# A change to a kernel

A Trainium2 kernel in raw Bass. Each change is traced through the code before it is run; then its result is given, and at the end why.

## The inputs

From the reference program:

~~~python
kernel_name = 'mk_flamingo_gated_d2_seqx_r8_44a6c0'
~~~

The reference program's inputs, by name, type and shape:

~~~text
x: float32 [8, 56, 256]
ctx_2048: float32 [8, 1500, 256]
mask_BxSx4224_bf0: bool [8, 56, 528]
g_xattn: float32 [2]
g_ffn: float32 [2]
L0_xattn_Wq: float32 [256, 256]
L0_xattn_bq: float32 [256]
L0_xattn_Wkv: float32 [256, 512]
L0_xattn_bkv: float32 [512]
L0_xattn_Wp: float32 [256, 256]
L0_xattn_bp: float32 [256]
L0_ffn_kernel: float32 [256, 256]
L0_ffn_bias: float32 [256]
L1_xattn_wq: float32 [256, 256]
L1_xattn_wk: float32 [256, 256]
L1_xattn_wv: float32 [256, 256]
L1_xattn_wo: float32 [256, 256]
L1_ffn_w_gating: float32 [2, 256, 1024]
L1_ffn_w_linear: float32 [1024, 256]
~~~

## The kernel

This version passes the check below. Parts that the changes do not touch are left out, as marked.

~~~python
import math
from contextlib import ExitStack
import concourse.bass as bass
from concourse import mybir
ALU = mybir.AluOpType
ACT = mybir.ActivationFunctionType
F32 = mybir.dt.float32
BF16 = mybir.dt.bfloat16
I16 = mybir.dt.int16
I32 = mybir.dt.int32
AX_X = mybir.AxisListType.X
AX_XY = mybir.AxisListType.XY
B, S, D = 8, 56, 256
# ... lines 14 to 17 left out
ALLK = B * KEYS
KT = 125
NKT = ALLK // KT
CH = 500
NCH = ALLK // CH
GR = 1000
NG = ALLK // GR
KPC = CH // KT
KPG = GR // KT
PAIRS = HEADS // 2
TPP = 2 * ROWS // 128
NT = PAIRS * TPP
# ... lines 30 to 41 left out
class Steps:
    def __init__(self, eng, sem):
        self.eng, self.sem, self.n = eng, sem, 0
    def __call__(self, ins):
        self.n += 1
        ins.then_inc(self.sem, 1)
        self.eng.wait_ge(self.sem, self.n)
def per_row(ap, n):
    p, k = ap.shape
    return ap.unsqueeze(2).to_broadcast([p, k, n])
def build(nc, x, ctx, g_xattn, g_ffn, Wq, bq, Wkv, bkv, Wp, bp, ffn_k, ffn_b,
          wq1, wk1, wv1, wo1, w_gating, w_linear, out, debug=None):
    kT_dram = nc.dram_tensor("kT_split", (3, D, ALLK), BF16).ap()
    ctxT_dram = nc.dram_tensor("ctxT", (2, 128, ALLK), F32).ap()
# ... lines 56 to 59 left out
    ctx_rows = ctx.rearrange("b k d -> (b k) d")
    with ExitStack() as whole:
        def tensor(scope, name, shape, dt):
            return scope.enter_context(nc.sbuf_tensor(name, shape, dt))
        def psum(scope, name, shape, dt):
            return scope.enter_context(nc.psum_tensor(name, shape, dt))
        def sem(scope, name):
            return scope.enter_context(nc.semaphore(name))
# ... lines 68 to 74 left out
        sums = tensor(whole, "sums", [128, NT, NCH], F32)
        v_int = tensor(whole, "v_int", [128, NKT * D], BF16)
        v_int3 = v_int[:, :].rearrange("p (t d) -> p t d", d=D)
        with ExitStack() as c:
# ... lines 79 to 96 left out
            ident_ready, ident_zero = sem(c, "ident_ready"), sem(c, "ident_zero")
            x_loaded, wq_loaded, steps1 = sem(c, "x_loaded"), sem(c, "wq_loaded"), sem(c, "steps1")
            var_ready, std_ready, xn_ready = sem(c, "var_ready"), sem(c, "std_ready"), sem(c, "xn_ready")
            xT_ready, xT_copied, q_ready = sem(c, "xT_ready"), sem(c, "xT_copied"), sem(c, "q_ready")
            qi_ready, qT_ready, qT_copied = sem(c, "qi_ready"), sem(c, "qT_ready"), sem(c, "qT_copied")
            qT_stored, sq_stored, sq_loaded = sem(c, "qT_stored"), sem(c, "sq_stored"), sem(c, "sq_loaded")
            sqT_ready, sqT_copied, sqr_ready = sem(c, "sqT_ready"), sem(c, "sqT_copied"), sem(c, "sqr_ready")
# ... lines 104 to 116 left out
                sp.wait_ge(qT_stored, 16)
            @block.gpsimd
            def _(pool):
                for i, m in enumerate((identf, identb)):
                    nc.gpsimd.memset(m[:, :], 1.0).then_inc(ident_zero, 1)
                    pool.wait_ge(ident_zero, i + 1)
                    nc.gpsimd.affine_select(out=m[:, :], in_=m[:, :], compare_op=ALU.is_equal, fill=0.0, base=0,
                                            pattern=[[-1, 128]], channel_multiplier=1).then_inc(ident_ready, 1)
            @block.vector
            def _(dve):
                step = Steps(dve, steps1)
                dve.wait_ge(x_loaded, 16)
                step(nc.vector.tensor_reduce(st[:, 0, :], x_sb[:, :, :], AX_X, ALU.add))
                step(nc.vector.tensor_scalar(st[:, 1, :], st[:, 0, :], 1.0 / D, None, ALU.mult))
                step(nc.vector.tensor_tensor(xc[:, :, :], x_sb[:, :, :], per_row(st[:, 1, :], D), ALU.subtract))
                step(nc.vector.tensor_tensor(xs[:, :, :], xc[:, :, :], xc[:, :, :], ALU.mult))
                step(nc.vector.tensor_reduce(st[:, 2, :], xs[:, :, :], AX_X, ALU.add))
                nc.vector.tensor_scalar(st[:, 3, :], st[:, 2, :], 1.0 / D, EPS, ALU.mult, ALU.add).then_inc(var_ready, 1)
                dve.wait_ge(std_ready, 1)
                step(nc.vector.reciprocal(st[:, 5, :], st[:, 4, :]))
                nc.vector.tensor_tensor(xs[:, :, :], xc[:, :, :], per_row(st[:, 5, :], D), ALU.mult).then_inc(xn_ready, 1)
                dve.wait_ge(wq_loaded, 32)
                dve.wait_ge(q_ready, 1)
                step(nc.vector.tensor_tensor(q[:, :, :], q_ps[0:RT, :].rearrange("p (j d) -> p j d", d=D),
                                             bq_bc[:, :].unsqueeze(1).to_broadcast([RT, NRT, D]), ALU.add))
                q_heads = q[:, :, :].rearrange("p j (h e) -> p (j h) e", e=HD)
                step(nc.vector.tensor_reduce(am[:, 0, :], q_heads, AX_X, ALU.max, apply_absolute_value=True))
                step(nc.vector.tensor_scalar(am[:, 1, :], am[:, 0, :], 0.25 / 127.0, 1e-8, ALU.mult, ALU.max))
                step(nc.vector.reciprocal(am[:, 2, :], am[:, 1, :]))
                step(nc.vector.tensor_scalar(am[:, 0, :], am[:, 2, :], 0.25, None, ALU.mult))
                step(nc.vector.tensor_tensor(qi16[:, :, :].rearrange("p j (h e) -> p (j h) e", e=HD), q_heads,
                                             per_row(am[:, 0, :], HD), ALU.mult))
                nc.vector.tensor_copy(qi[:, :, :], qi16[:, :, :]).then_inc(qi_ready, 1)
                dve.wait_ge(sqT_ready, 1)
                nc.vector.tensor_copy(sqT[:, :], s_ps[0:HEADS, 0:ROWS]).then_inc(sqT_copied, 1)
                dve.wait_ge(sqr_ready, 1)
                step(nc.vector.tensor_copy(sq_tile[:, :], s_ps2[:, 0:NT]))
                step(nc.vector.tensor_scalar(sq_neg[:, :], sq_tile[:, :], -1.0, None, ALU.mult))
            @block.scalar
            def _(act):
                act.wait_ge(var_ready, 1)
                nc.scalar.activation(st[:, 4, :], st[:, 3, :], ACT.Sqrt).then_inc(std_ready, 1)
                act.wait_ge(xT_ready, 1)
                nc.scalar.activation(xnT[:, :, :], xT_ps[:, :, 0:ROWS], ACT.Copy).then_inc(xT_copied, 1)
                act.wait_ge(qT_ready, 1)
                nc.scalar.activation(qT[:, :, :], qT_ps[:, :, 0:ROWS], ACT.Copy).then_inc(qT_copied, 1)
            @block.tensor
            def _(pe):
                pe.wait_ge(ident_ready, 2)
                pe.wait_ge(xn_ready, 1)
                for h in range(2):
                    for j in range(NRT):
                        m = pe.transpose(xT_ps[:, h, j * RT:(j + 1) * RT], xs[:, j, h * 128:(h + 1) * 128], identf[0:RT, 0:RT])
                m.then_inc(xT_ready, 1)
                pe.wait_ge(xT_copied, 1)
                pe.wait_ge(wq_loaded, 32)
                for j in range(NRT):
                    for h in range(2):
                        m = pe.matmul(q_ps[0:RT, j * D:(j + 1) * D], xnT[:, h, j * RT:(j + 1) * RT], wq[:, h, :],
                                      start=(h == 0), stop=(h == 1))
                m.then_inc(q_ready, 1)
                pe.wait_ge(qi_ready, 1)
                for j in range(NRT):
                    m = pe.transpose(s_ps[0:HEADS, j * RT:(j + 1) * RT], am[:, 1, j * HEADS:(j + 1) * HEADS], identf[0:RT, 0:RT])
                m.then_inc(sqT_ready, 1)
                for h in range(2):
                    for j in range(NRT):
                        m = pe.transpose(qT_ps[:, h, j * RT:(j + 1) * RT], qi[:, j, h * 128:(h + 1) * 128], identb[0:RT, 0:RT])
                m.then_inc(qT_ready, 1)
                pe.wait_ge(sq_loaded, 16)
                pe.transpose(s_ps2[:, 0:NT], sq_rows[:, :], identf[0:NT, 0:NT]).then_inc(sqr_ready, 1)
        with ExitStack() as c:
            v_f32 = tensor(c, "v_f32", [KT, NKT, D], F32)
# ... lines 190 to 195 stand in the diff
                view = v_int[:, space[0]:space[0] + words]
                space[0] += words
                return view if dt == BF16 else view.bitcast(dt)
            ctx_in = [stage(KPC * D, F32)[0:KT, :].rearrange("p (j d) -> p j d", d=D) for _ in range(2)]
            ctxT = [stage(2 * CH, F32).rearrange("p (c k) -> p c k", c=2) for _ in range(2)]
            kf = [stage(KPC * D, F32)[0:KT, :] for _ in range(2)]
            kq = stage(KPC * D, I16)[0:KT, :]
            k1, k2, k3 = ([stage(2 * CH, BF16).rearrange("p (c k) -> p c k", c=2) for _ in range(2)] for _ in range(3))
            r1 = [stage(2 * CH, F32).rearrange("p (c k) -> p c k", c=2) for _ in range(2)]
            xT_ps = psum(c, "cT_ps", [128, 2, 512], F32)
            kv_ps = psum(c, "kv_ps", [128, 4, 512], F32)
            kT_ps = psum(c, "kT_ps", [128, 2, 512], F32)
# ... lines 208 to 217 stand in the diff
            def loop(eng, body):
                body(0, 0, 0, first=True)
                with eng.Fori(0, NCH // 2 - 1) as i:
                    body(2 * i + 1, 1, i)
                    body(2 * i + 2, 0, i + 1)
                body(NCH - 1, 1, NCH // 2 - 1, last=True)
            @block.sync
# ... lines 225 to 254 stand in the diff
                    pe.wait_ge(ctx_loaded[b], 16 * (r + 1))
                    if not (isinstance(n, int) and n == 0):
                        pe.wait_ge(cT_copied, n)
                    for h in range(2):
                        for j in range(KPC):
                            m = pe.transpose(xT_ps[:, h, j * KT:(j + 1) * KT], ctx_in[b][:, j, h * 128:(h + 1) * 128],
                                             identf[0:KT, 0:KT])
                    m.then_inc(cT_ready, 1)
                def turn_keys(n, b):
                    pe.wait_ge(kd_ready, n + 1)
                    if not (isinstance(n, int) and n == 0):
                        pe.wait_ge(r1_ready, n)
                    for h in range(2):
                        for j in range(KPC):
                            m = pe.transpose(kT_ps[:, h, j * KT:(j + 1) * KT], kf[b][:, j * D + h * 128:j * D + (h + 1) * 128],
                                             identf[0:KT, 0:KT])
                    m.then_inc(kT_ready, 1)
                pe.wait_ge(wkv_loaded, 32)
                turn(0, 0, 0)
                def body(n, b, r, first=False, last=False):
# ... lines 275 to 287 stand in the diff
                turn_keys(NCH - 1, 1)
            @block.scalar
            def _(act):
                def body(n, b, r, first=False):
# ... lines 292 to 301 stand in the diff
                        act.wait_ge(k_stored[b], KDMA * r)
                    nc.scalar.activation(k1[b], kT_ps[:, :, 0:CH], ACT.Copy).then_inc(k1_ready, 1)
                    act.wait_ge(r1_ready, n + 1)
                    nc.scalar.activation(k2[b], r1[b], ACT.Copy).then_inc(k2_ready, 1)
                body(0, 0, 0, first=True)
                body(1, 1, 0)
                with act.Fori(1, NCH // 2) as i:
# ... lines 309 to 314 stand in the diff
                    pool.wait_ge(k2_ready, n + 1)
# ... lines 316 to 341 stand in the diff
                    nc.vector.tensor_reduce(ks[:, 0, :], heads, AX_X, ALU.max, apply_absolute_value=True).then_inc(steps2, 1)
                    dve.wait_ge(steps2, done + 1)
                    nc.vector.tensor_scalar(ks[:, 1, :], ks[:, 0, :], 1.0 / 127.0, 1e-8, ALU.mult, ALU.max).then_inc(steps2, 1)
                    dve.wait_ge(steps2, done + 2)
                    nc.vector.reciprocal(ks[:, 2, :], ks[:, 1, :]).then_inc(steps2, 1)
                    dve.wait_ge(steps2, done + 3)
                    nc.vector.tensor_tensor(qheads, heads, per_row(ks[:, 2, :], HD), ALU.mult).then_inc(steps2, 1)
                    dve.wait_ge(steps2, done + 4)
                    nc.vector.tensor_tensor(heads, qheads, per_row(ks[:, 1, :], HD), ALU.mult).then_inc(kd_ready, 1)
                def remainder(n, b):
                    dve.wait_ge(k1_ready, n + 1)
# ... lines 353 to 358 stand in the diff
                    project(n, b)
                    if not first:
                        remainder(n - 1, 1 - b)
                body(0, 0, first=True)
                body(1, 1)
                with dve.Fori(1, NCH // 2) as i:
                    body(2 * i, 0)
                    body(2 * i + 1, 1)
                remainder(NCH - 1, 1)
            streaming.close()
            vm = tensor(c, "vm", [KT, D], F32)
            vc = tensor(c, "vc", [128, 3, 2], F32)
            vb = tensor(c, "vb", [128, 2, 2, 128], F32)
            rsv_bc = tensor(c, "rsv_bc", [128, D], F32)
            names = ("vmax_ready", "vmT_ready", "vb_ready", "bc_ready", "steps2b")
            vmax_ready, vmT_ready, vb_ready, bc_ready, steps2b = (sem(c, n) for n in names)
            with nc.Block() as block:
# ... lines 376 to 383 stand in the diff
                    step(nc.vector.reciprocal(vc[:, 2, :], vc[:, 1, :]))
                    nc.vector.tensor_copy(vb[:, :, :, :], vc[:, 1:3, :].unsqueeze(3).to_broadcast([128, 2, 2, 128])) \
                        .then_inc(vb_ready, 1)
                    dve.wait_ge(bc_ready, 1)
                    nc.vector.tensor_copy(sv_bc[:, :], kv_ps[:, 0, 0:D]).then_inc(steps2b, 1)
                    step.n += 1
                    step(nc.vector.tensor_copy(rsv_bc[:, :], kv_ps[:, 1, 0:D]))
                    v_rounded = v_int[0:KT, :].bitcast(I16)
                    step(nc.vector.tensor_tensor(v_rounded.rearrange("p (t d) -> p t d", d=D), v_f32[:, :, :],
                                                 rsv_bc[0:KT, :].unsqueeze(1).to_broadcast([KT, NKT, D]), ALU.mult))
                    step(nc.vector.tensor_copy(v_int[0:KT, :], v_rounded))
                @block.tensor
                def _(pe):
                    pe.wait_ge(vmax_ready, 1)
                    for h in range(2):
                        m = pe.transpose(xT_ps[:, h, 0:KT], vm[:, h * 128:(h + 1) * 128], identf[0:KT, 0:KT])
                    m.then_inc(vmT_ready, 1)
                    pe.wait_ge(vb_ready, 1)
                    for k in range(2):
                        for h in range(2):
                            m = pe.matmul(kv_ps[:, k, h * 128:(h + 1) * 128], vb[:, k, h, :], identf[:, :], start=True, stop=True)
                    m.then_inc(bc_ready, 1)
        with ExitStack() as c:
            keys = [tensor(c, f"keys{i}", [128, ALLK], BF16) for i in range(2)]
            q_stat = tensor(c, "q_stat", [128, PAIRS, 2 * ROWS], BF16)
            probs = tensor(c, "probs", [128, P_RING, GR], I16)
            probsT = tensor(c, "probsT", [128, PT_RING, KPG * 128], BF16)
            mx = tensor(c, "mx", [128, NCH], F32)
            m_tile = tensor(c, "m_tile", [128, NT], F32)
            nbias = tensor(c, "nbias", [128, NT], F32)
            x_ps = [psum(c, f"x_ps{i}", [128, 512], F32) for i in range(X_RING)]
            m_ps = [psum(c, f"m_ps{i}", [128, 512], F32) for i in range(M_RING)]
            t_ps = [psum(c, f"t_ps{i}", [128, KPG * 128], BF16) for i in range(T_RING)]
            o_ps = psum(c, "o_ps", [128, 512], F32)
            names = ("pads_zero", "q_loaded", "keys_loaded0", "keys_loaded1", "scores_ready", "probs_ready", "mscores_ready",
                     "max_ready", "max_done", "bias_ready", "turned", "copied_act", "copied_dve", "av_done", "o_copied")
            (pads_zero, q_loaded, keys_loaded0, keys_loaded1, scores_ready, probs_ready, mscores_ready,
             max_ready, max_done, bias_ready, turned, copied_act, copied_dve, av_done, o_copied) = (sem(c, n) for n in names)
            keys_loaded = (keys_loaded0, keys_loaded1)
            block3 = ExitStack()
            block = block3.enter_context(nc.Block())
            def tiles(eng, body):
                for pair in range(PAIRS):
                    body(pair * TPP, pair, 0)
                    with eng.Fori(1, TPP - 1) as t:
                        body(pair * TPP + t, pair, t)
                    body(pair * TPP + TPP - 1, pair, TPP - 1)
            @block.sync
            def _(sp):
                def load_keys(pair):
                    for hh in range(2):
                        for s in range(3):
                            r = 64 * hh + HD * s
                            h = 2 * pair + hh
                            sp.dma_start(keys[pair % 2][r:r + HD, :], kT_dram[s, HD * h:HD * (h + 1), :]) \
                                .then_inc(keys_loaded[pair % 2], 16)
                sp.wait_ge(pads_zero, 3)
                load_keys(0)
                q_src = qT_dram.rearrange("(g hh d) r -> hh d g r", hh=2, d=HD)
                for hh in range(2):
                    for s in range(3):
                        r = 64 * hh + HD * s
                        sp.dma_start(q_stat[r:r + HD, :, hh * ROWS:(hh + 1) * ROWS], q_src[hh]).then_inc(q_loaded, 16)
                load_keys(1)
                for pair in range(2, PAIRS):
                    sp.wait_ge(scores_ready, NCH * TPP * (pair - 1))
                    load_keys(pair)
            @block.gpsimd
            def _(pool):
                for t in (keys[0][:, :], q_stat[:, :, :], keys[1][:, :]):
                    nc.gpsimd.memset(t.bitcast(F32) if len(t.shape) == 2 else t.rearrange("p a b -> p (a b)").bitcast(F32), 0.0) \
                        .then_inc(pads_zero, 1)
            @block.tensor
            def _(pe):
                q_flat = q_stat[:, :, :].rearrange("p a b -> p (a b)")
                def max_scores(n, k, pair):
                    if not (isinstance(n, int) and n == 0 and k < M_RING):
                        pe.wait_ge(max_ready, NCH * n + (k - M_RING + 1))
                    if k == 0:
                        pe.wait_ge(keys_loaded[pair % 2], 96 * (pair // 2 + 1))
                    pe.matmul(m_ps[k % M_RING][:, 0:CH], q_flat[:, bass.ds(n * 128, 128)],
                              keys[pair % 2][:, k * CH:(k + 1) * CH], start=True, stop=True).then_inc(mscores_ready, 1)
                def scores(n, k, pair):
                    if not (isinstance(n, int) and n == 0 and k < X_RING):
                        pe.wait_ge(probs_ready, NCH * n + (k - X_RING + 1))
                    pe.matmul(x_ps[k % X_RING][:, 0:CH], q_flat[:, bass.ds(n * 128, 128)],
                              keys[pair % 2][:, k * CH:(k + 1) * CH], start=True, stop=True).then_inc(scores_ready, 1)
                def turn(n, g):
                    pe.wait_ge(probs_ready, NCH * n + 2 * g + 2)
                    if not (isinstance(n, int) and n == 0 and g < T_RING):
                        wait_copied(n, g - T_RING)
                    for k in range(KPG):
                        m = pe.transpose(t_ps[g % T_RING][0:KT, k * 128:(k + 1) * 128],
                                         probs[:, g % P_RING, k * KT:(k + 1) * KT].bitcast(BF16), identb[:, :])
# ... lines 478 to 484 left out
                def weigh(n, g, pair):
                    wait_copied(n, g)
                    if g == 0 and not (isinstance(n, int) and n == 0):
                        pe.wait_ge(o_copied, n)
                    for k in range(KPG):
                        m = pe.matmul(o_ps[:, 0:PP], probsT[0:KT, g % PT_RING, k * 128:(k + 1) * 128],
                                      v_int3[0:KT, g * KPG + k, pair * PP:(pair + 1) * PP],
# ... lines 492 to 494 left out
                for k in range(NCH):
                    max_scores(0, k, 0)
                def body(n, pair, t):
                    first = isinstance(t, int) and t == 0
                    last = isinstance(t, int) and t == TPP - 1
                    start = first and pair == 0
                    for g in range(NG):
                        for k in (2 * g, 2 * g + 1):
                            scores(n, k, pair)
                        if not (last and pair == PAIRS - 1):
                            for k in (2 * g, 2 * g + 1):
                                max_scores(n + 1, k, pair + 1 if last else pair)
                        if g >= 1:
                            turn(n, g - 1)
                        elif not start:
                            turn(n - 1, NG - 1)
                        if g >= 2:
                            weigh(n, g - 2, pair)
                        elif not start:
                            weigh(n - 1, NG - 2 + g, pair - 1 if first else pair)
                tiles(pe, body)
# ... lines 516 to 518 left out
            def copy_turned(eng, by_act, n, g):
                eng.wait_ge(turned, NG * n + g + 1)
                if not (isinstance(n, int) and n == 0 and g < PT_RING):
                    eng.wait_ge(av_done, NG * n + g - PT_RING + 1)
                dst, src = probsT[0:KT, g % PT_RING, :], t_ps[g % T_RING][0:KT, :].bitcast(I16)
                if by_act:
                    nc.scalar.activation(dst, src, ACT.Copy).then_inc(copied_act, 1)
# ... lines 526 to 528 left out
            def _(act):
                def body(n, pair, t):
                    start = isinstance(n, int) and n == 0
                    for g in range(NG):
                        for k in (2 * g, 2 * g + 1):
                            act.wait_ge(scores_ready, NCH * n + k + 1)
                            if k == 0:
                                act.wait_ge(bias_ready, n + 1)
                            if k % 2 == 0 and not (start and g < P_RING):
                                act.wait_ge(turned, NG * n + g - P_RING + 1)
                            nc.scalar.activation(probs[:, g % P_RING, (k % 2) * CH:(k % 2 + 1) * CH], x_ps[k % X_RING][:, 0:CH],
                                                 ACT.Exp, bias=nbias[:, bass.ds(n, 1)], scale=sq_tile[:, bass.ds(n, 1)],
                                                 accum_out=sums[:, bass.ds(n, 1), k:k + 1].rearrange("p a b -> p (a b)")) \
                                .then_inc(probs_ready, 1)
                        if g >= 1 and act_evacuates(g - 1):
                            copy_turned(act, True, n, g - 1)
                assert not act_evacuates(NG - 1)
                tiles(act, body)
            @block.vector
            def _(dve):
                def largest(n, k):
                    if k == 0 and not (isinstance(n, int) and n == 0):
                        dve.wait_ge(bias_ready, n)
                    dve.wait_ge(mscores_ready, NCH * n + k + 1)
                    nc.vector.tensor_reduce(mx[:, k:k + 1], m_ps[k % M_RING][:, 0:CH], AX_X, ALU.max).then_inc(max_ready, 1)
                def bias(n):
                    dve.wait_ge(max_ready, NCH * n + NCH)
                    nc.vector.tensor_reduce(m_tile[:, bass.ds(n, 1)], mx[:, :], AX_X, ALU.max).then_inc(max_done, 1)
                    dve.wait_ge(max_done, n + 1)
                    nc.vector.tensor_scalar(nbias[:, bass.ds(n, 1)], m_tile[:, bass.ds(n, 1)], sq_neg[:, bass.ds(n, 1)], LN255,
                                            ALU.mult, ALU.add).then_inc(bias_ready, 1)
                def copy_out(n):
                    dve.wait_ge(av_done, NG * n + NG)
                    nc.vector.tensor_copy(o_sb[:, bass.ds(n, 1), :], o_ps[:, 0:PP].unsqueeze(1)).then_inc(o_copied, 1)
                for k in range(NCH):
                    largest(0, k)
                bias(0)
                def body(n, pair, t):
                    start = isinstance(n, int) and n == 0
                    last = isinstance(n, int) and n == NT - 1
                    for g in range(NG):
                        if not last:
                            for k in (2 * g, 2 * g + 1):
                                largest(n + 1, k)
                        if g == 0 and not start:
                            copy_turned(dve, False, n - 1, NG - 1)
                        if g == 2 and not start:
                            copy_out(n - 1)
                        if g >= 1 and not act_evacuates(g - 1):
                            copy_turned(dve, False, n, g - 1)
                    if not last:
                        bias(n + 1)
                tiles(dve, body)
# ... lines 582 to 584 left out
        with ExitStack() as c:
# ... lines 586 to 608 left out
            def fp8(step, out_ap, src, tmp_m, tmp_t):
                step(nc.vector.tensor_scalar(tmp_m.bitcast(I32), src.bitcast(I32), 0x7F800000, None, ALU.bitwise_and))
                step(nc.vector.tensor_scalar(tmp_m, tmp_m, 2.0 ** -6, 1.5 * 2.0 ** 20, ALU.max, ALU.mult))
                step(nc.vector.tensor_tensor(tmp_t, src, tmp_m, ALU.add))
                step(nc.vector.tensor_tensor(tmp_t, tmp_t, tmp_m, ALU.subtract))
                step(nc.vector.tensor_scalar(tmp_m, tmp_t, 3.4e38 / 460.0, 0.0, ALU.mult, ALU.mult))
                return nc.vector.tensor_tensor(out_ap, tmp_t, tmp_m, ALU.add)
            with ExitStack() as cw:
# ... lines 617 to 622 left out
                (k_in_loaded, w_in_loaded, g_in_loaded, fb_loaded, wg_in_loaded, wl_in_loaded, kT_ready,
                 k_rb_ready, k_back_ready, kb_ready, sf_ready, wT_ready, wT_copied, steps4w, asteps4w) = (sem(cw, n) for n in names)
# ... lines 625 to 627 left out
                def _(sp):
                    sp.dma_start(k_in[:, :, :], ffn_k.rearrange("(c p) n -> p c n", p=128)).then_inc(k_in_loaded, 16)
                    for k, w in enumerate((wq1, wk1, wv1, wo1)):
# ... lines 631 to 642 left out
                def _(dve):
                    step = Steps(dve, steps4w)
                    dve.wait_ge(kT_ready, 1)
                    step(nc.vector.tensor_copy(kTf[:, :, :], banks[0][:, :].rearrange("p (f d) -> p f d", d=D)))
                    step(nc.vector.tensor_reduce(kst[:, 0, :], kTf[:, :, :], AX_X, ALU.max, apply_absolute_value=True))
                    step(nc.vector.tensor_scalar(kst[:, 1, :], kst[:, 0, :], 1.0 / 127.0, 1e-30, ALU.mult, ALU.max))
                    step(nc.vector.reciprocal(kst[:, 2, :], kst[:, 1, :]))
                    nc.vector.tensor_copy(kb[:, :, :], kst[:, 1, :].unsqueeze(2).to_broadcast([128, 2, 128])).then_inc(kb_ready, 1)
# ... lines 651 to 657 left out
                    step(nc.vector.tensor_reduce(fst[:, 0:1], fb_bc[:, :], AX_X, ALU.max, apply_absolute_value=True))
# ... lines 659 to 667 left out
                def _(act):
# ... lines 669 to 671 left out
                    for k in range(4):
                        nc.scalar.activation(wT[:, k, :, :], banks[4 + k][:, :].rearrange("p (c e) -> p c e", e=D), ACT.Copy) \
                            .then_inc(wT_copied, 1)
                @block.tensor
                def _(pe):
# ... lines 677 to 680 left out
                    m.then_inc(kT_ready, 1)
# ... lines 682 to 716 left out
            per = KEYS // KT * D * 2
            cr = [v_int[0:KT, i * per:(i + 1) * per].bitcast(F32).rearrange("p (k d) -> p k d", d=D) for i in range(2)]
            cT = [v_int[:, 2 * per + i * 4 * KEYS:2 * per + (i + 1) * 4 * KEYS].bitcast(F32).rearrange("p (c k) -> p c k", c=2)
                  for i in range(2)]
            NK1 = KEYS // KT + 1
            p1 = tensor(c, "p1", [S, KEYS + S], F32)
            p1T = tensor(c, "p1T", [KT, NK1, S], F32)
# ... lines 724 to 728 left out
            (o_scaled, o_stored, att_loaded, row_ready, turned4, turned4_copied, prod_ready, var_ready, std_ready,
             qk_ready, q_copied, k_copied, v_ready, v_copied, s_ready, max_ready, p_ready, pT_ready, pT_copied,
             av_ready, o1_ready, o1T_ready, o1T_copied, steps4, h_ready, h_used, tanh_in, tanh_ready, act_rdy, out_ready, out_stored) = (sem(c, n) for n in names)
            ctx_loaded = [sem(c, f"ctx4_loaded{i}") for i in range(2)]
            with ExitStack() as cx:
# ... lines 734 to 741 left out
                def rows_of(bk):
                    return [bk[j // 2][0:RT, (j % 2) * D:(j % 2 + 1) * D] for j in range(NRT)]
                @block.sync
                def _(sp):
                    def load_batch(b):
                        if b >= 2:
                            sp.wait_ge(av_ready, b - 1)
                        sp.dma_start(cT[b % 2], ctxT_dram.rearrange("c p k -> p c k")[:, :, b * KEYS:(b + 1) * KEYS]) \
                            .then_inc(ctx_loaded[b % 2], 16)
                        sp.dma_start(cr[b % 2], ctx[b].rearrange("(j p) d -> p j d", p=KT)).then_inc(ctx_loaded[b % 2], 16)
# ... lines 752 to 764 left out
                def _(dve):
                    step = Steps(dve, steps4)
                    def norm(k, src):
                        z = st[:, k, :, :]
                        step(nc.vector.tensor_reduce(z[:, 0, :], src, AX_X, ALU.add))
# ... lines 770 to 772 left out
                        step(nc.vector.tensor_reduce(z[:, 2, :], xs[:, :, :], AX_X, ALU.add))
                        nc.vector.tensor_scalar(z[:, 3, :], z[:, 2, :], 1.0 / D, EPS, ALU.mult, ALU.add).then_inc(var_ready, 1)
# ... lines 775 to 777 left out
                    def quantise(k, src):
                        z = st[:, k, :, :]
                        step(nc.vector.tensor_reduce(z[:, 0, :], src, AX_X, ALU.max, apply_absolute_value=True))
# ... lines 781 to 784 left out
                    def over_rows(vec):
                        return vec.unsqueeze(1).to_broadcast([RT, NRT, D])
                    def gated_sum(dst, x_old, branch, gate):
                        return nc.vector.scalar_tensor_tensor(out=dst, in0=branch, scalar=tg[:, gate:gate + 1], in1=x_old,
                                                              op0=ALU.mult, op1=ALU.add)
                    step(nc.vector.tensor_reduce(tot[:, 0, :], sums[:, :, :], AX_X, ALU.add))
# ... lines 791 to 795 left out
                    for j, p in enumerate(rows_of(banks[2:4])):
                        nc.vector.tensor_tensor(y[:, j, :], p, bp_bc[:, :], ALU.add).then_inc(steps4, 1)
# ... lines 798 to 804 left out
                    for j, p in enumerate(rows_of(banks[2:4])):
# ... lines 806 to 809 left out
                    step(nc.vector.tensor_tensor(y[:, :, :], y[:, :, :], over_rows(fbq[:, :]), ALU.add))
# ... lines 811 to 822 left out
                    for b in range(B):
                        z = bst[:, b, :]
                        dve.wait_ge(s_ready, b + 1)
                        for i in range(4):
                            w = CH if i < 3 else S
                            nc.vector.tensor_reduce(z[:, i:i + 1], banks[i][0:S, 0:w], AX_X, ALU.max).then_inc(steps4, 1)
                            step.n += 1
                        dve.wait_ge(steps4, step.n)
                        step(nc.vector.tensor_reduce(z[:, 4:5], z[:, 0:4], AX_X, ALU.max))
# ... lines 832 to 834 left out
                        step(nc.vector.tensor_reduce(z[:, 6:7], z[:, 0:4], AX_X, ALU.add))
# ... lines 836 to 841 left out
                    for j, p in enumerate(rows_of(banks[2:4])):
                        nc.vector.scalar_tensor_tensor(out=x3[:, j, :], in0=p, scalar=tg[:, 1:2], in1=x2[:, j, :],
                                                       op0=ALU.mult, op1=ALU.add).then_inc(steps4, 1)
# ... lines 845 to 849 left out
                    for i in range(HS // 2):
# ... lines 851 to 857 left out
                        step(nc.vector.tensor_scalar(e1[:, :, :], e1[:, :, :], 0.044715, 1.0, ALU.mult, ALU.add))
                        nc.vector.tensor_tensor(e2[:, :, :], e1[:, :, :], gate, ALU.mult).then_inc(tanh_in, 1)
                        dve.wait_ge(tanh_ready, i + 1)
                        step(nc.vector.tensor_scalar(e3[:, :, :], e3[:, :, :], 0.5, 0.5, ALU.mult, ALU.add))
# ... lines 862 to 869 left out
                    for j, p in enumerate(rows_of(banks[6:8])):
# ... lines 871 to 875 left out
                def _(act):
# ... lines 877 to 879 left out
                    def two_banks(dst, src):
                        for h in range(2):
                            nc.scalar.activation(dst[:, h, :], src[h][:, 0:ROWS], ACT.Copy).then_inc(turned4_copied, 1)
                    def two_bf16_banks(dst):
                        for h in range(2):
                            nc.scalar.activation(dst[:, h, :], banks[h][:, 0:ROWS // 2].bitcast(BF16), ACT.Copy).then_inc(turned4_copied, 1)
# ... lines 886 to 894 left out
                    for h in range(2):
                        nc.scalar.activation(q1T[:, h, :], banks[2 + h][:, 0:ROWS], ACT.Copy).then_inc(q_copied, 1)
                    for b in range(B):
# ... lines 898 to 901 left out
                        for i in range(4):
                            w = CH if i < 3 else S
                            nc.scalar.activation(p1[:, i * CH:i * CH + w], banks[i][0:S, 0:w], ACT.Exp, bias=z[:, 5:6],
# ... lines 905 to 908 left out
                        for i in range(2):
                            nc.scalar.activation(p1T[:, 6 * i:6 * i + 6, :], banks[4 + i][0:KT, 0:6 * S].rearrange("p (a s) -> p a s", s=S),
                                                 ACT.Copy).then_inc(pT_copied, 1)
                        nc.scalar.activation(p1T[0:S, NK1 - 1, :], banks[5][0:S, 6 * S:7 * S], ACT.Copy).then_inc(pT_copied, 1)
# ... lines 913 to 919 left out
                def _(pe):
# ... lines 921 to 932 left out
                    def rows_times(srcT, w, out_banks):
                        for j, p in enumerate(rows_of(out_banks)):
# ... lines 935 to 961 left out
                    for b in range(B):
                        pe.wait_ge(ctx_loaded[b % 2], 32 * (b // 2 + 1))
                        if b >= 1:
                            pe.wait_ge(p_ready, 4 * b)
                        for i in range(4):
                            for h in range(2):
                                if i < 3:
                                    m = pe.matmul(banks[i][0:S, 0:CH], q1T[:, h, b * S:(b + 1) * S], cT[b % 2][:, h, i * CH:(i + 1) * CH],
# ... lines 970 to 977 left out
                        for k in range(NK1):
                            w = KT if k < NK1 - 1 else S
                            i = min(k // 6, 1)
                            m = pe.transpose(banks[4 + i][0:w, (k - 6 * i) * S:(k - 6 * i + 1) * S], p1[:, k * KT:k * KT + w], identf[0:S, 0:S])
# ... lines 982 to 987 left out
                        for k in range(NK1):
                            w = KT if k < NK1 - 1 else S
# ... lines 990 to 1013 left out
                    for j, p in enumerate(rows_of(banks[6:8])):
# ... lines 1015 to 1035 left out
~~~

## The check

Each version is built for the chip and then run in the instruction-level simulator with its race detector on. The run must end, and the outputs must be finite and agree with the reference within bounds. A version can fail by a data race, a semaphore race, a deadlock, NaN or inf, wrong values, a read of memory that it has not written, or a refusal by the build. The simulator fills memory that was never written with NaN and refuses most reads of bytes that still belong to an earlier tile. The race detector takes semaphore waits and drains, with what follows from them, as order. Queue order serves between TensorE's matmuls and transposes, except in the row-tile case below; on another engine it does not order a compute instruction's write after an earlier compute instruction's read, whatever the distance. It also counts as data races, when nothing orders them, two engines on one PSUM bank and 32-partition quadrant, reads included; two matmuls from different row tiles of one tiling mode into one bank and quadrant; and two Pool instructions in which different Q7 cores both read or both write the same 16 partitions, the cores being counted from each operand's start partition. A wait on an engine's compute instruction covers its earlier compute instructions. Most reads of SBUF or PSUM bytes last written under another tensor's name are refused, padding included.

## Change 1, to the kernel above

~~~diff
--- before.py
+++ after.py
@@ -190,6 +190,7 @@
             wkv = tensor(c, "wkv", [128, 2, 2 * D], F32)
             bkv_bc = tensor(c, "bkv_bc", [KT, 2 * D], F32)
             ks = tensor(c, "ks", [KT, 3, KPC * HEADS], F32)
+            vmax = tensor(c, "vmax", [KT, NCH, D], F32)
             space = [0]
             def stage(n, dt):
                 words = n * (2 if dt == F32 else 1)
@@ -208,10 +209,10 @@
             ctx_loaded = [sem(c, f"ctx_loaded{i}") for i in range(2)]
             ctxT_stored = [sem(c, f"ctxT_stored{i}") for i in range(2)]
             k_stored = [sem(c, f"k_stored{i}") for i in range(2)]
-            names = ("wkv_loaded", "cT_ready", "cT_copied", "kv_ready", "kv_used", "kd_ready",
-                     "kT_ready", "k1_ready", "r1_ready", "k2_ready", "k3_ready", "steps2")
-            (wkv_loaded, cT_ready, cT_copied, kv_ready, kv_used, kd_ready,
-             kT_ready, k1_ready, r1_ready, k2_ready, k3_ready, steps2) = (sem(c, n) for n in names)
+            names = ("wkv_loaded", "cT_ready", "cT_copied", "kv_ready", "k_ready", "k_used", "kd_ready",
+                     "kT_ready", "k1_ready", "r1_ready", "k2_ready", "k3_ready", "steps2", "v_projected", "v_biased", "vmax_done")
+            (wkv_loaded, cT_ready, cT_copied, kv_ready, k_ready, k_used, kd_ready,
+             kT_ready, k1_ready, r1_ready, k2_ready, k3_ready, steps2, v_projected, v_biased, vmax_done) = (sem(c, n) for n in names)
             streaming = ExitStack()
             block = streaming.enter_context(nc.Block())
             KDMA = 3 * 16
@@ -225,30 +226,11 @@
             def _(sp):
                 sp.dma_start(wkv[:, :, :], Wkv.rearrange("(c p) n -> p c n", p=128)).then_inc(wkv_loaded, 16)
                 sp.dma_start(bkv_bc[:, :], bkv.partition_broadcast(KT)).then_inc(wkv_loaded, 16)
-                def load(n, b):
-                    sp.dma_start(ctx_in[b], ctx_rows[bass.ds(n * CH, CH), :].rearrange("(j p) d -> p j d", p=KT)) \
-                        .then_inc(ctx_loaded[b], 16)
-                load(0, 0)
-                def body(n, b, first=False, last=False):
-                    if not last:
-                        if not first:
-                            sp.wait_ge(cT_ready, n)
-                        load(n + 1, 1 - b)
-                    sp.wait_ge(cT_copied, n + 1)
-                    sp.dma_start(ctxT_dram.rearrange("c p k -> p c k")[:, :, bass.ds(n * CH, CH)], ctxT[b]).then_inc(ctxT_stored[b], 16)
-                    if not first:
-                        store_keys(n - 1, 1 - b)
-                def store_keys(n, b):
-                    sp.wait_ge(k3_ready, n + 1)
-                    for s, ksplit in enumerate((k1, k2, k3)):
-                        sp.dma_start(kT_dram[s].rearrange("(c p) k -> p c k", p=128)[:, :, bass.ds(n * CH, CH)],
-                                     ksplit[b]).then_inc(k_stored[b], 16)
                 for n in range(NCH):
-                    body(n, n % 2, first=(n == 0), last=(n == NCH - 1))
-                store_keys(NCH - 1, 1)
-                for b in range(2):
-                    sp.wait_ge(ctxT_stored[b], 16 * NCH // 2)
-                    sp.wait_ge(k_stored[b], KDMA * NCH // 2)
+                    if n >= 2:
+                        sp.wait_ge(cT_ready, n - 1)
+                    sp.dma_start(ctx_in[n % 2], ctx_rows[n * CH:(n + 1) * CH, :].rearrange("(j p) d -> p j d", p=KT)) \
+                        .then_inc(ctx_loaded[n % 2], 16)
             @block.tensor
             def _(pe):
                 def turn(n, b, r):
@@ -275,13 +257,19 @@
                     if not last:
                         turn(n + 1, 1 - b, r + b)
                     pe.wait_ge(cT_copied, n + 1)
-                    for j in range(KPC):
-                        if not first:
-                            pe.wait_ge(kv_used, KPC * n + j - KPC + 1)
-                        for h in range(2):
-                            m = pe.matmul(kv_ps[0:KT, j, :], ctxT[b][:, h, j * KT:(j + 1) * KT], wkv[:, h, :],
-                                          start=(h == 0), stop=(h == 1))
-                        m.then_inc(kv_ready, 1)
+                    for part in range(2):
+                        for j in range(KPC):
+                            if not first and part == 0 and j % 2 == 0:
+                                pe.wait_ge(k_used, 2 * n + j // 2 - 1)
+                            if not first and part == 1 and j == 0:
+                                pe.wait_ge(v_projected, n)
+                            for h in range(2):
+                                m = pe.matmul(kv_ps[0:KT, 2 * part + j // 2, (j % 2) * D:(j % 2 + 1) * D],
+                                              ctxT[b][:, h, j * KT:(j + 1) * KT], wkv[:, h, part * D:(part + 1) * D],
+                                              start=(h == 0), stop=(h == 1))
+                            if part == 0 and j % 2 == 1:
+                                m.then_inc(k_ready, 1)
+                    m.then_inc(kv_ready, 1)
                     if not first:
                         turn_keys(n - 1, 1 - b)
                 loop(pe, body)
@@ -292,10 +280,22 @@
                     act.wait_ge(cT_ready, n + 1)
                     if not (isinstance(n, int) and n < 2):
                         act.wait_ge(ctxT_stored[b], 16 * r)
-                        act.wait_ge(kv_ready, KPC * (n - 1))
+                        act.wait_ge(kv_ready, n - 1)
                     nc.scalar.activation(ctxT[b], xT_ps[:, :, 0:CH], ACT.Copy).then_inc(cT_copied, 1)
+                    act.wait_ge(kv_ready, n + 1)
+                    nc.scalar.activation(v_f32[:, bass.ds(n * KPC, KPC), :].rearrange("p t d -> p (t d)"),
+                                         kv_ps[0:KT, 2:4, :].rearrange("p a b -> p (a b)"), ACT.Copy).then_inc(v_projected, 1)
                     if not first:
                         split(n - 1, 1 - b, r - 1 + b)
+                    act.wait_ge(cT_copied, n + 1)
+                    act.dma_start(ctxT_dram.rearrange("c p k -> p c k")[:, :, bass.ds(n * CH, CH)], ctxT[b]).then_inc(ctxT_stored[b], 16)
+                    if not (isinstance(n, int) and n < 2):
+                        store_keys(n - 2, b)
+                def store_keys(n, b):
+                    act.wait_ge(k3_ready, n + 1)
+                    for s, ksplit in enumerate((k1, k2, k3)):
+                        act.dma_start(kT_dram[s].rearrange("(c p) k -> p c k", p=128)[:, :, bass.ds(n * CH, CH)],
+                                      ksplit[b]).then_inc(k_stored[b], 16)
                 def split(n, b, r):
                     act.wait_ge(kT_ready, n + 1)
                     if not (isinstance(n, int) and n < 2):
@@ -309,6 +309,11 @@
                     body(2 * i, 0, i)
                     body(2 * i + 1, 1, i)
                 split(NCH - 1, 1, NCH // 2 - 1)
+                for b in range(2):
+                    store_keys(NCH - 2 + b, b)
+                for b in range(2):
+                    act.wait_ge(ctxT_stored[b], 16 * NCH // 2)
+                    act.wait_ge(k_stored[b], KDMA * NCH // 2)
             @block.gpsimd
             def _(pool):
                 def body(n, b, r):
@@ -316,26 +321,39 @@
                     if not (isinstance(n, int) and n < 2):
                         pool.wait_ge(k_stored[b], KDMA * r)
                     nc.gpsimd.tensor_tensor(k3[b], r1[b], k2[b], ALU.subtract).then_inc(k3_ready, 1)
-                body(0, 0, 0)
-                body(1, 1, 0)
-                with pool.Fori(1, NCH // 2) as i:
+                def add_bias(n):
+                    pool.wait_ge(v_projected, n + 1)
+                    v = v_f32[:, bass.ds(n * KPC, KPC), :]
+                    nc.gpsimd.tensor_tensor(v, v, bkv_bc[:, D:2 * D].unsqueeze(1).to_broadcast([KT, KPC, D]), ALU.add) \
+                        .then_inc(v_biased, 1)
+                pool.wait_ge(wkv_loaded, 32)
+                add_bias(0)
+                for n in range(2):
+                    add_bias(n + 1)
+                    body(n, n, 0)
+                with pool.Fori(1, NCH // 2 - 1) as i:
+                    add_bias(2 * i + 1)
                     body(2 * i, 0, i)
+                    add_bias(2 * i + 2)
                     body(2 * i + 1, 1, i)
+                add_bias(NCH - 1)
+                body(NCH - 2, 0, NCH // 2 - 1)
+                body(NCH - 1, 1, NCH // 2 - 1)
             @block.vector
             def _(dve):
                 dve.wait_ge(wkv_loaded, 32)
                 bk = bkv_bc[:, 0:D]
-                bv = bkv_bc[:, D:2 * D]
                 PER = 4
                 def project(n, b):
-                    for j in range(KPC):
-                        dve.wait_ge(kv_ready, KPC * n + j + 1)
+                    for j in range(2):
+                        dve.wait_ge(k_ready, 2 * n + j + 1)
                         if j == 0 and not (isinstance(n, int) and n < 2):
                             dve.wait_ge(kT_ready, n - 1)
-                        nc.vector.tensor_tensor(kf[b][:, j * D:(j + 1) * D], kv_ps[0:KT, j, 0:D], bk, ALU.add).then_inc(steps2, 1)
-                        nc.vector.tensor_tensor(v_f32[:, bass.ds(n * KPC + j, 1), :],
-                                                kv_ps[0:KT, j:j + 1, D:2 * D], bv.unsqueeze(1), ALU.add).then_inc(kv_used, 1)
-                    done = n * (KPC + PER) + KPC
+                        nc.vector.tensor_tensor(kf[b][:, 2 * j * D:2 * (j + 1) * D].rearrange("p (t d) -> p t d", d=D),
+                                                kv_ps[0:KT, j, :].rearrange("p (t d) -> p t d", d=D),
+                                                bk.unsqueeze(1).to_broadcast([KT, 2, D]), ALU.add).then_inc(k_used, 1)
+                    dve.wait_ge(k_used, 2 * (n + 1))
+                    done = n * PER
                     dve.wait_ge(steps2, done)
                     heads = kf[b].rearrange("p (h e) -> p h e", e=HD)
                     qheads = kq.rearrange("p (h e) -> p h e", e=HD)
@@ -353,6 +371,9 @@
                     if not (isinstance(n, int) and n < 2):
                         dve.wait_ge(k3_ready, n - 1)
                     nc.vector.tensor_tensor(r1[b], kT_ps[:, :, 0:CH], k1[b], ALU.subtract).then_inc(r1_ready, 1)
+                    dve.wait_ge(v_biased, n + 1)
+                    nc.vector.tensor_reduce(vmax[:, bass.ds(n, 1), :], v_f32[:, bass.ds(n * KPC, KPC), :].rearrange("p t d -> p d t"),
+                                            AX_X, ALU.max, apply_absolute_value=True).then_inc(vmax_done, 1)
                 def body(n, b, first=False, last=False):
                     if not first:
                         dve.wait_ge(kd_ready, n)
@@ -376,8 +397,7 @@
                 @block.vector
                 def _(dve):
                     step = Steps(dve, steps2b)
-                    nc.vector.tensor_reduce(vm[:, :], v_f32[:, :, :].rearrange("p t d -> p d t"), AX_X, ALU.max,
-                                            apply_absolute_value=True).then_inc(vmax_ready, 1)
+                    nc.vector.tensor_reduce(vm[:, :], vmax[:, :, :].rearrange("p t d -> p d t"), AX_X, ALU.max).then_inc(vmax_ready, 1)
                     dve.wait_ge(vmT_ready, 1)
                     step(nc.vector.tensor_reduce(vc[:, 0, :], xT_ps[:, :, 0:KT], AX_X, ALU.max))
                     step(nc.vector.tensor_scalar(vc[:, 1, :], vc[:, 0, :], 1.0 / 127.0, 1e-8, ALU.mult, ALU.max))
~~~

### Trace

1. Hunks in order.
 - `vmax` [KT, NCH, D] F32 is new in SBUF.
 - Semaphores: `kv_used` goes; `k_ready`, `k_used`, `v_projected`, `v_biased`, `vmax_done` come.
 - SP now only loads: `wkv`, `bkv_bc` and `ctx_in`.
 - PE: K goes to `kv_ps` banks 0-1, V to banks 2-3, two 256-column groups per bank. `kv_ready` rises once per chunk.
 - ACT: copies V into `v_f32`, issues the stores of `ctxT` and `k1..k3`, and takes the final DMA waits.
 - Pool: `add_bias` in place on `v_f32`, shifted against the `k3` body.
 - DVE: `project` does K only, in two ops; `remainder` adds a chunk maximum into `vmax`.
 - Next block: `vm` reduces `vmax`, not `v_f32`.

2. Sizes. The later `for i in range(4)` with CH for i < 3 gives KEYS = 1500, so ALLK = 12000, NKT = 96, NCH = 24. `vmax` takes 24·256·4 = 24576 B. Known neighbours: `v_f32` 98304, `v_int` 49152, `wkv` 4096, `bkv_bc` 2048, then about 4 KiB for `vm`, `vc`, `vb`, `rsv_bc`. With `vmax` that is about 178 KiB. `sums` and `ks` add about 6 KiB if HEADS is 16. The whole-kernel tensors of lines 68 to 74 are left out, so no total forms. About 24 KiB of the roughly 208 KiB usable stays for them, and the visible ones are small (x rows, identities, `o_sb`, `sv_bc`). No overflow is shown.

3. PE writing K. The wait is `k_used >= 2n + j//2 - 1`. n=1: 1 before bank 0, 2 before bank 1. n=12: 23, 24. n=23: 45, 46. DVE increments twice per chunk, so 2n-1 is the read of bank 0 of chunk n-1 and 2n is that of bank 1. `k_ready` rises after j=1 and j=3; DVE waits 2n+1 and 2n+2. DVE therefore reads a bank only when both its groups are done. Does the second `start` in a bank damage the first group? The Trainium skill's PSUM page states that it clears bits, not data, and the first group is already complete. Closed.

4. V banks. PE waits `v_projected >= n` at part 1, j=0. ACT reads `kv_ps[0:KT, 2:4, :]` after `kv_ready >= n+1`, which follows the last V matmul. While ACT reads banks 2-3, PE can reach only `kT_ps`. No shared bank. The ACT operand is 1024 contiguous fp32 on each side, and reading several PSUM banks in one instruction is allowed.

5. `ctxT[b]` reuse. ACT at n waits `kv_ready >= n-1`: with one increment per chunk that is chunk n-2, the last PE reader of this buffer. It also waits `ctxT_stored[b] >= 16*r`; at n=2, r=1, the store of chunk 0. The new store waits `cT_copied >= n+1` on ACT itself before issue, so the activation has landed. Each store on one `ctxT_stored[b]` is waited before the next is issued, so increments do not mix.

6. Key stores. `store_keys(n-2, b)` first runs at n=2 for chunk 0; the tail stores chunks 22 and 23. Before `k1[b]` is overwritten, `split(n)` should wait `k_stored[b] >= 48r`. `act.wait_ge(k_stored[b], KDMA * r)` is printed. At n=2 the wait is 48, and chunk 0 was stored in body(2), before split(2) in body(3). For n=22 and 23 the previous stores are 20 and 21, issued in bodies 22 and 23. Could three new DMAs meet an old wait? `store_keys(n)` needs `k3_ready >= n+1`, and Pool reaches that only after its own `k_stored` wait for chunk n-2. Closed. `k1` and `k2` have landed too: Pool's `k2_ready` wait covers ACT's earlier instructions, and ACT waits on Pool's k3.

7. SP loads. Load n waits `cT_ready >= n-1`, which is the transpose of chunk n-2, the reader of `ctx_in[n%2]`. PE waited that chunk's 16 first, so `ctx_loaded[b]` never has two loads in flight. n=23 waits 22. Closed.

8. Can the engines lock? ACT body(n) waits `kv_ready n+1`. PE needs `k_used 2n` from DVE project(n-1) and `v_projected n` from ACT body(n-1), both earlier. Then ACT split(n-1) waits for kT(n-1), which PE issues after its matmuls, and for r1(n-1) from DVE body(n), after project(n). Project(n) needs K of chunk n, already available. DVE remainder(n-2), in body(n-1), ends by waiting `v_biased n-1`, so add_bias(n-2). Pool order is add_bias(0), add_bias(1), body(0), add_bias(2), body(1), and so on. Thus add_bias(n-2) comes after body(n-4), whose k2 came from split(n-4) in ACT body(n-3). No forward dependence.

9. ACT waiting for Pool: `store_keys(n-2)` in ACT body(n) needs Pool body(n-2), which follows add_bias(n-1), needing `v_projected n` from ACT body(n-1). It also needs k2(n-2), from split(n-2) in ACT body(n-1), and store n-4, issued in ACT body(n-2). All are earlier. End: `Fori(1, 11)` finishes with add_bias(22), body(21); then add_bias(23), body(22), body(23). That makes 24 biases and 24 bodies. ACT does split(23) before the last stores. No cycle.

10. DVE steps. Per chunk `steps2` gets four increments (reduce, scalar, reciprocal, product); `done = n*4` and waits are done through done+4. n=0 starts at 0, n=23 at 92. The reads of `kf[b]` follow `k_used >= 2(n+1)`, so the two projections have landed. `ks` and `kq` are overwritten after `kd_ready >= n` in body, which covers the last reader. PE's read of `kf[b]` is covered by `kT_ready >= n-1`. Closed.

11. `v_f32` chain: ACT writes chunk n, Pool waits `v_projected n+1` and adds in place, DVE waits `v_biased n+1` and reads. Chunks are disjoint. Pool has no PSUM operand, and all its operands start at partition 0, so its cores keep to their own partitions. `wkv_loaded 32` precedes the bias read.

12. Is `tensor_reduce` into `vmax[:, bass.ds(n, 1), :]` legal? Output [125,1,256], input [125,256,4] reduced over X: 256 values each side, in d order. The ranks differ in how the 1 is placed. Elementwise calls here match shapes exactly; for reduces the printed calls include `mx[:, k:k+1]`, which keeps a unit dimension. The hardware operand is plain steps and counts. Some builder risk stays, but nothing printed refuses it.

13. `vmax` across the block boundary. The last reduce raises `vmax_done`, which nobody waits on, and the next DVE instruction in the new block reads `vmax`. The Trainium skill's VectorE page warns that same-engine read-after-write needs a semaphore. What stands between is `streaming.close()`, the Block exit. The kernel already relies on Block exit across engines: `sq_neg` and `v_int` are written by DVE and read by DVE or PE in later blocks with no shared semaphore. That last write was waited by DVE through `step`, so this proves a barrier, not a drain. An all-engine barrier is described as drain plus wait on each engine; a drain would order this write. This is the weakest link.

14. Values. The maximum of absolute values over four rows, then over 24 chunks, equals the old single reduce. V is fp32 copy plus fp32 add, with the values as before. All 24 slots of `vmax` are written by remainder(0) through remainder(23), so no NaN is read. DRAM tensors are complete through ACT's final waits: 16·12 and 48·12.

15. Weighing. Counters, banks, ring reuse and engine order all close. The riskiest new access is the `vm` reduce of `vmax` right after the block exit, closed by `streaming.close()` if its barrier drains DVE; were it not to, a data race would come first. Behind it stand the unit-dimension output and the unseen space total. The forecast is a pass.

Verdict before the run: it passes the check (chance of passing: 77 in 100).

### Result

The version passed the check.

## Why change 1 passed

A near version failed with a data race:

~~~text
PsumBankConflict: PSUM bank conflict (core 0): Activation READ(kv_ps) and the earlier DVE READ(kv_ps) both use PSUM bank 2, partitions 0-31, and nothing orders them: the earlier instruction is DVE instruction #19 and engine Activation is only synchronized with DVE instructions through #18.
Prior Instruction I-604 : DVE TensorTensor wait:S[kv_ready]>=1 out=[dt.float32@v_int_set+4048:[[12288, 125], [1, 256]]] in=[dt.float32@kv_ps_set:[[2048, 125], [1, 256]], dt.float32@bkv_bc_set:[[512, 125], [1, 256]]] op=AluOpType.add  update:S[kv_used]++1
[cut]
~~~

From that version to this one (the hunks that bear on the fault; one other is left out):

~~~diff
--- before.py
+++ after.py
@@ -258,13 +258,17 @@
                         turn(n + 1, 1 - b, r + b)
                     pe.wait_ge(cT_copied, n + 1)
-                    for j in range(KPC):
-                        if not first:
-                            pe.wait_ge(kv_used, KPC * n + j - KPC + 1)
-                            if j == 0:
+                    for part in range(2):
+                        for j in range(KPC):
+                            if not first and part == 0 and j % 2 == 0:
+                                pe.wait_ge(k_used, 2 * n + j // 2 - 1)
+                            if not first and part == 1 and j == 0:
                                 pe.wait_ge(v_projected, n)
-                        for h in range(2):
-                            m = pe.matmul(kv_ps[0:KT, j, :], ctxT[b][:, h, j * KT:(j + 1) * KT], wkv[:, h, :],
-                                          start=(h == 0), stop=(h == 1))
-                        m.then_inc(kv_ready, 1)
+                            for h in range(2):
+                                m = pe.matmul(kv_ps[0:KT, 2 * part + j // 2, (j % 2) * D:(j % 2 + 1) * D],
+                                              ctxT[b][:, h, j * KT:(j + 1) * KT], wkv[:, h, part * D:(part + 1) * D],
+                                              start=(h == 0), stop=(h == 1))
+                            if part == 0 and j % 2 == 1:
+                                m.then_inc(k_ready, 1)
+                    m.then_inc(kv_ready, 1)
                     if not first:
                         turn_keys(n - 1, 1 - b)
@@ -277,8 +281,9 @@
                     if not (isinstance(n, int) and n < 2):
                         act.wait_ge(ctxT_stored[b], 16 * r)
-                        act.wait_ge(kv_ready, KPC * (n - 1))
+                        act.wait_ge(kv_ready, n - 1)
                     nc.scalar.activation(ctxT[b], xT_ps[:, :, 0:CH], ACT.Copy).then_inc(cT_copied, 1)
-                    act.wait_ge(kv_ready, KPC * (n + 1))
-                    nc.scalar.activation(v_f32[:, bass.ds(n * KPC, KPC), :], kv_ps[0:KT, :, D:2 * D], ACT.Copy).then_inc(v_projected, 1)
+                    act.wait_ge(kv_ready, n + 1)
+                    nc.scalar.activation(v_f32[:, bass.ds(n * KPC, KPC), :].rearrange("p t d -> p (t d)"),
+                                         kv_ps[0:KT, 2:4, :].rearrange("p a b -> p (a b)"), ACT.Copy).then_inc(v_projected, 1)
                     if not first:
                         split(n - 1, 1 - b, r - 1 + b)
@@ -341,10 +346,12 @@
                 PER = 4
                 def project(n, b):
-                    for j in range(KPC):
-                        dve.wait_ge(kv_ready, KPC * n + j + 1)
+                    for j in range(2):
+                        dve.wait_ge(k_ready, 2 * n + j + 1)
                         if j == 0 and not (isinstance(n, int) and n < 2):
                             dve.wait_ge(kT_ready, n - 1)
-                        nc.vector.tensor_tensor(kf[b][:, j * D:(j + 1) * D], kv_ps[0:KT, j, 0:D], bk, ALU.add).then_inc(kv_used, 1)
-                    dve.wait_ge(kv_used, KPC * (n + 1))
+                        nc.vector.tensor_tensor(kf[b][:, 2 * j * D:2 * (j + 1) * D].rearrange("p (t d) -> p t d", d=D),
+                                                kv_ps[0:KT, j, :].rearrange("p (t d) -> p t d", d=D),
+                                                bk.unsqueeze(1).to_broadcast([KT, 2, D]), ALU.add).then_inc(k_used, 1)
+                    dve.wait_ge(k_used, 2 * (n + 1))
                     done = n * PER
                     dve.wait_ge(steps2, done)
~~~

The easiest place to break is `kv_ps`, now read by two engines. In the near version bank `j` held K in `0:D` and V in `D:2 * D`. ACT waited only `kv_ready >= KPC * (n + 1)`, a PE count, and read `kv_ps[0:KT, :, D:2 * D]` across all four banks. DVE could still be reading `kv_ps[0:KT, j, 0:D]`. The message names that pair of engines: the DVE `TensorTensor` with `wait:S[kv_ready]>=1`, chunk 0 and j = 0, against an Activation read of bank 2, `kv_ps`'s first bank. The columns differ, the bank and partitions do not.

The rule stands in the check and on the PSUM skill page: two engines may not use one bank and quadrant together, reads included.

The matmul output `kv_ps[0:KT, 2 * part + j // 2, ...]` now puts K in the first two banks and V in the last two. DVE reads only `kv_ps[0:KT, j, :]` for j in 0, 1, and ACT only `kv_ps[0:KT, 2:4, :]`, so they never share a bank of `kv_ps`. PE is held off by `pe.wait_ge(k_used, 2 * n + j // 2 - 1)` and `pe.wait_ge(v_projected, n)`. Two K groups share a bank, but `k_ready` rises only after the second.

On a chip. No chip run of this version is shown, and a pass in the simulator leaves that open.

The trace in hindsight. The forecast was right. Steps 3 and 4 decided it: K in banks 0-1 for DVE, V in banks 2-3 for ACT, each guarded against PE. The pass settles three doubts for the check: the space total of step 2, the unit-dimension `vmax` output of step 12, and the `vmax` read after `streaming.close()` in step 13. Step 2 rested on left-out tensors and an assumed HEADS of 16. Step 13 rested on how the Block exit orders DVE's last write, since nothing waits on `vmax_done`; the pass does not show the mechanism. Step 4 compared ACT's banks with PE's and left the ACT against DVE comparison to the bank lists of steps 3 and 4, though the near version fell there.

To carry over. When part of a PSUM evacuation moves to a second engine, list the banks and partitions each engine reads between waits; disjoint columns of one bank do not suffice, so where the two engines share a 32-partition quadrant either the banks must be disjoint or a wait must order the two readers.
